# A change to a kernel

A Trainium2 kernel in raw Bass. Each change is traced through the code before it is run; then its result is given, and at the end why.

## The inputs

From the reference program:

~~~python
kernel_name = 'mk_macaron_d1_jaxref_r8_9a9d88'
~~~

The reference program's inputs, by name, type and shape:

~~~text
L0_attn_X: float32 [16, 256, 256]
L0_attn_Wq: float32 [256, 512]
L0_attn_Wk: float32 [256, 256]
L0_attn_Wv: float32 [256, 256]
L0_attn_Wo: float32 [512, 256]
L0_ffn_w_norm: float32 [256]
L0_ffn_w_router: float32 [256, 32]
L0_ffn_w_gate: float32 [32, 256, 176]
L0_ffn_w_up: float32 [32, 256, 176]
L0_ffn_w_down: float32 [32, 176, 256]
L0_ffn_sw_gate: float32 [256, 704]
L0_ffn_sw_up: float32 [256, 704]
L0_ffn_sw_down: float32 [704, 256]
L0_ffn_w_shared_gate: float32 [256, 1]
~~~

## The kernel

This version passes the check below. Parts that the changes do not touch are left out, as marked.

~~~python
from contextlib import ExitStack
import numpy as np
import concourse.bass as bass
from concourse import mybir
P = 128
F32 = mybir.dt.float32
F32R = mybir.dt.float32r
BF16 = mybir.dt.bfloat16
I32 = mybir.dt.int32
U32 = mybir.dt.uint32
ALU = mybir.AluOpType
ACT = mybir.ActivationFunctionType
AX = mybir.AxisListType
SEQS, SEQ, C = 16, 256, 256
T = SEQS * SEQ
KC = C // P
HEADS, KV_HEADS, HD = 16, 8, 32
REP = HEADS // KV_HEADS
E, TOPK, FE = 32, 4, 176
FS = 704
CAP = 128
LN_EPS, RMS_EPS = 1e-5, 1e-6
BLK = 512
NB = T // BLK
TJ = BLK // P
MT = 6
LAST = FS - 5 * P
GU = 2 * MT - 1
RW = E + 2
PAD = P
# ... lines 31 to 37 left out
HELD_X = 4
ZW = C + E
TILES = T // P
# ... lines 41 to 43 left out
class Stage:
    def __init__(self, signals):
        self.signals = signals
# ... lines 47 to 53 left out
def split_matmul(nc, out, w_hi, w_lo, x_hi, x_lo, first, last):
    nc.tensor.matmul(out, w_hi, x_hi, start=first, stop=False)
    nc.tensor.matmul(out, w_lo, x_hi, start=False, stop=False)
    return nc.tensor.matmul(out, w_hi, x_lo, start=False, stop=last)
class SharedWeights:
    def __init__(self, nc, m, ins, sb, sem):
        self.ins, self.m, self.nc = ins, m, nc
        self.gate = sb("raw_gate", [P, KC, FS], F32)
        self.up = sb("raw_up", [P, KC, FS], F32)
        self.down = sb("raw_down", [P, MT, C], F32)
        self.gu_loaded = sem("raw_gu_loaded")
        self.down_loaded = sem("raw_down_loaded")
        self.hi_made = sem("shared_hi_made")
# ... lines 67 to 82 stand in the diff
        self.gu_total = len(self.gu_splits)
# ... lines 84 to 104 stand in the diff
        dve.wait_ge(self.down_hi_made, 1)
        for hi, lo, raw in self.down_splits:
            dve.tensor_tensor(lo, raw, hi.bitcast(F32), ALU.subtract).then_inc(self.lo_made, 1)
        dve.tensor_copy(self.m.down_lo[LAST:P, MT - 1, :], self.m.zeros[LAST:P, 0:C]).then_inc(self.lo_made, 1)
class AttentionWeights:
    def __init__(self, nc, m, ins, sb, sem):
        self.ins, self.m = ins, m
# ... lines 112 to 114 left out
        self.loaded = sem("attention_loaded")
        self.hi_made = sem("attention_hi_made")
        self.splits = []
    def list_splits(self):
        m = self.m
        for k in range(KC):
            for group in range(2):
                for r in range(REP):
                    q = self.q[:, k, :].rearrange("p (g j r d) -> p g r j d", g=2, r=REP, d=HD)[:, group, r]
                    n = REP * group + r
                    hi = m.qk_hi[:, k, n, :].rearrange("p (j d) -> p j d", d=HD)
                    lo = m.qk_lo[:, k, n, :].rearrange("p (j d) -> p j d", d=HD)
# ... lines 127 to 130 left out
    def load_tables(self, sp):
# ... lines 132 to 138 left out
        for dst, src in loads:
            sp.dma_start(dst, src).then_inc(self.loaded, 16)
        self.n_loads = len(loads) + 3
    def load_projections(self, sp):
        for dst, name in ((self.q, "Wq"), (self.k, "Wk"), (self.v, "Wv")):
            sp.dma_start(dst[:], self.ins[name].rearrange("(k p) n -> p k n", p=P)).then_inc(self.loaded, 16)
    def high_part(self, act, n):
        if n == 0:
            act.wait_ge(self.loaded, 16 * self.n_loads)
        hi, lo, raw = self.splits[n]
        act.copy(hi, raw).then_inc(self.hi_made, 1)
    def low_part(self, dve, n):
        hi, lo, raw = self.splits[n]
        dve.wait_ge(self.hi_made, n + 1)
        dve.tensor_tensor(lo, raw, hi.bitcast(F32), ALU.subtract)
class Front:
    def __init__(self, nc, m, src, sb, sem):
        self.m, self.src = m, src
# ... lines 157 to 161 left out
        self.half = sb("half", [P, 2, TJ], F32)
# ... lines 163 to 175 left out
    def load(self, sp, b, q):
        sp.dma_start(self.x[:, q], self.src[bass.ds(b * BLK, BLK), :].rearrange("(j p) c -> p j c", p=P)
                     ).then_inc(self.x_loaded[q], 16)
    def step(self, dve, ins, apart=False):
# ... lines 180 to 185 left out
    def statistics(self, dve, b, q, n):
        dve.wait_ge(self.x_loaded[q], 16 * (n + 1))
        for j in range(TJ):
            ins = dve.bn_stats(self.stats[:, j, :], self.x[:, q, j, :])
        self.step(dve, ins, apart=True)
        for j in range(TJ):
            ins = dve.bn_aggr(self.moments[:, q, j, :], self.stats[:, j, :])
        self.step(dve, ins)
        var, var_in = self.moments[:, q, :, 1], self.var_in
        self.step(dve, dve.tensor_scalar(var_in[:, q, 0, :], var, LN_EPS, None, ALU.add))
        self.step(dve, dve.reciprocal(var_in[:, q, 1, :], var_in[:, q, 0, :]))
        self.step(dve, dve.tensor_tensor(var_in[:, q, 1, :], var_in[:, q, 1, :], var, ALU.mult))
        dve.tensor_scalar(var_in[:, q, 1, :], var_in[:, q, 1, :], RMS_EPS, None, ALU.add).then_inc(self.vars_ready, 1)
    def scales(self, pool, b, q):
        pool.wait_ge(self.vars_ready, b + 1)
        pool.tensor_tensor(self.rstd[:, q], self.var_in[:, q], self.m.neg_half[:], ALU.pow).then_inc(self.rstd_ready, 1)
        pool.tensor_scalar(self.back[:, q], self.moments[:, q, :, 0], -1.0, None, ALU.mult)
        pool.wait_ge(self.rstd_ready, b + 1)
        pool.tensor_tensor(self.z_scale[:, q], self.rstd[:, q, 0], self.rstd[:, q, 1], ALU.mult)
        pool.tensor_scalar(self.half[:, q], self.rstd[:, q, 0], 0.5, None, ALU.mult).then_inc(self.factors_ready, 1)
        pool.wait_ge(self.factors_ready, b + 1)
# ... lines 207 to 288 stand in the diff
        def sb(name, shape, dt, scope=ctx):
            return scope.enter_context(nc.sbuf_tensor(f"{name}_{tag}", shape, dt))
        def psum(name, shape):
            return ctx.enter_context(nc.psum_tensor(f"{name}_{tag}", shape, F32))
        signals = []
        begun = {}
        def sem(name, total=0):
            if name not in m.shared:
                m.shared[name] = (nc.alloc_semaphore(name=name), total)
                signals.append(m.shared[name][0])
                begun[signals[-1]] = 0
            else:
                begun[m.shared[name][0]] = m.shared[name][1]
            return m.shared[name][0]
        def reached(engine, signal, value):
            engine.wait_ge(signal, begun.get(signal, 0) + value)
# ... lines 305 to 309 left out
        LEAD = 18
# ... lines 311 to 319 left out
        gathered_rows = sb("rows", [P, HELD_ROWS, ZW], F32)
# ... lines 321 to 326 left out
        weights, attention_weights = None, None
        with ExitStack() as until_routed:
# ... lines 329 to 333 left out
            if attention_next:
                weights = SharedWeights(nc, m, ins, lambda name, shape, dt: sb(name, shape, dt, until_routed), sem)
# ... lines 336 to 348 left out
        base = sb("base", [P, HELD_X, TJ, C], F32)
# ... lines 350 to 369 left out
        silu = sb("silu", [P, 2, BLK], F32)
        act_gu = sb("act_gu", [P, 2, BLK], F32)
        a_hi = sb("a_hi", [P, MT, BLK], F32R)
# ... lines 373 to 380 stand in the diff
        base = [base[:, n] for n in range(HELD_X)] + [base_fourth[:]]
        back = [x[:, 0], x[:, 1], spare[:, 0], spare[:, 1]]
        zT = [psum(f"zT{k}", [P, BLK]) for k in range(KC)]
        small = psum("small", [P, BLK])
        logits = small[:, 0:TJ * RW].rearrange("p (j e) -> p j e", e=RW)
        upto = small[:, 256:256 + P]
# ... lines 387 to 417 left out
        gu_ready = sem("gu_ready", GU * NB)
        silu_ready = sem("silu_ready", MT * NB)
        prod_ready = sem("prod_ready", MT * NB)
        a_hi_ready = sem("a_hi_ready", MT * NB)
        a_lo_ready = sem("a_lo_ready", MT * NB)
# ... lines 423 to 456 left out
        def pieces_beside(e):
            first = LEAD + 2 * e + e // 2
# ... lines 459 to 479 left out
        def make_z(r, pieces=range(TJ)):
# ... lines 481 to 484 left out
            for j in pieces:
                nc.scalar.activation(z[:, q, j, :], x[:, q, j, :], ACT.Identity, bias=front.z_shift[:, q, j:j + 1],
                                     scale=front.z_scale[:, q, j:j + 1]).then_inc(z_ready, 1)
        def x_hi_parts(r):
# ... lines 489 to 491 left out
            for k in range(KC):
                reached(act, zT_ready, r * KC + k + 1)
                nc.scalar.activation(x_hi[h][:, k, :], zT[k][:], ACT.Copy, scale=m.w_norm[:, k:k + 1]).then_inc(hi_ready, 1)
        def x_lo_parts(r):
            for k in range(KC):
                reached(dve, hi_ready, r * KC + k + 1)
                dve.scalar_tensor_tensor(out=x_lo[held(r)][:, k, :], in0=zT[k][:], scalar=m.w_norm[:, k:k + 1],
                                         in1=x_hi[held(r)][:, k, :].bitcast(F32), op0=ALU.mult,
                                         op1=ALU.subtract).then_inc(lo_ready, 1)
        def input_split(pe):
            reached(pe, lo_ready, KC)
        def on_sync(sp, before, following):
# ... lines 504 to 511 left out
            def store_z(r):
                reached(sp, z_ready, TJ * (r + 1))
                sp.dma_start(block_rows(m.z_rows, r)[:, :, 0:C], z[:, r % 2]).then_inc(z_stored[r % 2], 16)
            def store_probs(r):
                reached(sp, probs_ready, r + 1)
                sp.dma_start(block_rows(m.z_rows, r)[:, :, C:ZW], probs[:, r % 2]).then_inc(probs_stored[r % 2], 16)
            def store_base(r):
                reached(sp, base_ready, TJ * (r + 1))
                sp.dma_start(block_rows(acc, r), base[held(r)]).then_inc(base_stored, 16)
            def store_out(b):
# ... lines 522 to 525 left out
                sp.dma_start(block_rows(acc, b), base[held(b)]).then_inc(out_stored[held(b)], 16)
# ... lines 527 to 544 left out
            def load_down(e):
                sp.dma_start(w_down[:, e % HELD_W, :, :], ins["w_down"][e].rearrange("(p k) n -> p k n", k=2)
                             ).then_inc(w_down_loaded[e % HELD_W], 16)
            def slot(b, f, r, s):
# ... lines 549 to 558 left out
                store_counts(r)
                if r == NB - 1:
                    load_ranks()
                if s is not None and s + 1 < NB:
# ... lines 563 to 568 stand in the diff
            if before:
                before.wait_stored(sp)
            if attention_weights:
                attention_weights.load_tables(sp)
# ... lines 573 to 579 left out
            for e in range(HELD_W):
                load_gate_up(e)
                load_down(e)
            for e in range(HELD_W, E):
# ... lines 584 to 586 left out
                load_down(e)
# ... lines 588 to 606 left out
        def on_gpsimd(pool, before, following):
            def make_base(r):
                q = r % 2
                reached(pool, front.scales_ready, r + 1)
                if MERGED <= r < NB - 1:
                    reached(pool, out_stored[held(r)], 16)
                for j in range(TJ):
                    pool.tensor_scalar(base[held(r)][:, j, :], x[:, q, j, :], front.base_scale[:, q, j:j + 1],
                                       front.base_shift[:, q, j:j + 1], ALU.mult, ALU.add).then_inc(base_ready, 1)
            def gather(e):
# ... lines 617 to 619 left out
                pool.indirect_dma_start(
                    out=gathered_rows[:, n, :], out_offset=None, in_=m.z_rows,
                    in_offset=bass.IndirectOffsetOnAxis(ap=slots[:, e:e + 1], axis=0),
                    bounds_check=last_row, oob_is_err=False).then_inc(gathered[n], 16)
            def add(e):
                at_least(pool, added, 16 * e)
                reached(pool, y_scaled, e + 1)
                pool.indirect_dma_start(
                    out=acc, out_offset=bass.IndirectOffsetOnAxis(ap=slots[:, e:e + 1], axis=0),
# ... lines 629 to 634 stand in the diff
            for r in range(1, NB - 2):
                if r > 1 or not before:
                    front.scales(pool, r, r % 2)
                make_base(r)
                if weights and r == 1:
                    weights.high_down(pool)
            for r in range(NB - 2, NB):
                front.scales(pool, r, r % 2)
            for r in range(NB - 2, NB):
                make_base(r)
            for q in range(2):
                reached(pool, z_stored[q], 16 * (NB // 2))
# ... lines 647 to 652 stand in the diff
            for e in range(E):
                add(e)
                if e + HELD_ROWS < E:
                    gather(e + HELD_ROWS)
        def on_tensor(pe, before, following):
            def turn_logits(r):
                reached(pe, lT_taken, r + 1)
                at_least(pe, counted, r)
                for j in range(TJ):
                    last = nc.tensor.transpose(logits[:, j, :], logitsT[0:RW, j * P:(j + 1) * P], m.ident[0:RW, 0:RW])
                last.then_inc(logits_ready, 1)
            def count(r):
                reached(pe, chosen_ready, r + 1)
                for j in range(TJ):
                    at = slice(j * E, (j + 1) * E)
                    for k in range(TOPK):
                        last = nc.tensor.matmul(upto[at, :], chosen[:, j * TOPK + k, :], m.upto[:], start=k == 0,
                                                stop=k == TOPK - 1)
                last.then_inc(pos_ready, 1)
            def tile_starts():
                reached(pe, counted, NB)
                reached(pe, rank_loaded, 16 * 4)
                nc.tensor.matmul(starts, m.earlier[:], rank[:, :, P - 1], start=True, stop=True).then_inc(starts_ready, 1)
            def find(r):
                reached(pe, in_tile_ready, 1)
                at_least(pe, lists_ready, r if r > 4 else r - 1)
                for n in range(4):
                    g, e = divmod(r * 4 + n, E8)
                    at = slice(g * TILES, (g + 1) * TILES)
                    last = nc.tensor.matmul(listed(r)[:, n, :], in_tile[at, e, :], rank[at, e, :], start=True, stop=True)
                last.then_inc(listed_ready, 1)
# ... lines 684 to 690 stand in the diff
                    elif (c - behind) % 2 == 0:
                        reached(pe, silu_ready, b * MT + (c - behind) // 2 + 1)
                    else:
                        reached(pe, prod_ready, b * MT + (c - behind) // 2 + 1)
                last = split_matmul(nc, gu_bank(b, c)[:], m.gu_hi[:, k, c, :], m.gu_lo[:, k, c, :],
# ... lines 696 to 698 left out
            def down_proj(b, j, mts):
                bank = down_bank(b, j)
                if mts[0] == 0:
# ... lines 702 to 707 left out
                    if weights and b == 0 and j == 0:
                        reached(pe, weights.lo_made, weights.total)
                at = slice(j * P, (j + 1) * P)
# ... lines 711 to 812 left out
            def turn_products(e):
                reached(pe, prod_done, e + 1)
                reached(pe, xT_copied, min(e + 2, E))
                for k in range(2):
                    last = nc.tensor.transpose(prodT_ps[:, k, :], prod[:, e % 2, k:FE:2], m.ident[:])
# ... lines 818 to 825 left out
                for k in range(2):
                    last = nc.tensor.matmul(y_ps, prodT[:, e % 2, k, :], w_down[:, n, k, :], start=k == 0, stop=k == 1)
                last.then_inc(y_ready, 1)
# ... lines 829 to 835 stand in the diff
                slot(b, *ROUTES[b])
            lead()
            turn_rows(0)
# ... lines 839 to 854 left out
        def on_scalar(act, before, following):
            def take_logits(r):
                reached(act, lT_ready, r + 1)
                at_least(act, logits_ready, r)
                nc.scalar.copy(logitsT[0:RW, :], zT[0][0:RW, :]).then_inc(lT_taken, 1)
            def exponentials(r):
# ... lines 861 to 865 left out
                nc.scalar.activation(warm[:], m.w_norm[:, 0:1], ACT.Silu).then_inc(warmed, 1)
            def silu_of(b, mt):
# ... lines 868 to 872 left out
                else:
                    nc.scalar.activation(silu[LAST:P, mt % 2, :], bank[0:LAST, :], ACT.Silu).then_inc(silu_ready, 1)
            def a_hi_part(b, mt):
# ... lines 876 to 878 left out
                nc.scalar.copy(a_hi[rows_, mt, :], act_gu[rows_, mt % 2, :]).then_inc(a_hi_ready, 1)
# ... lines 880 to 929 left out
            def followup(p):
                if p < LAST_PIECE:
                    b, i = piece_of(p)
                    if i < GU * HALVES and i % 4 == 1:
# ... lines 934 to 945 left out
                at_least(act, added, 16 * (e - HELD_Y + 1))
                nc.scalar.activation(y[:, e % HELD_Y, :], y_ps, ACT.Copy,
                                     scale=gathered_rows[:, e % HELD_ROWS, C + e:C + e + 1]).then_inc(y_scaled, 1)
# ... lines 949 to 958 stand in the diff
            for b in range(1, MERGED):
                slot(b, *ROUTES[b])
            for p in range(0, LEAD):
# ... lines 962 to 974 left out
        def on_vector(dve, before, following):
            def step(ins_, apart=False):
                front.step(dve, ins_, apart)
            def statistics(r):
                if r < NB:
                    front.statistics(dve, r, r % 2, r // 2)
# ... lines 981 to 1011 left out
            def take_counts(r):
                reached(dve, pos_ready, r + 1)
                at_least(dve, counts_stored[r % 2], 16 * (r // 2))
                dve.tensor_copy(counts[:, r % 2, :], upto).then_inc(counted, 1)
# ... lines 1016 to 1026 left out
            def list_tiles():
# ... lines 1028 to 1030 left out
                dve.tensor_copy(rank[:, :, P - 1], m.tile_f[:].to_broadcast([P, E8])).then_inc(in_tile_ready, 1)
            def list_experts(r):
# ... lines 1033 to 1042 left out
                dve.scalar_tensor_tensor(out=slots[:, r * 4:(r + 1) * 4], in0=token[:, s], scalar=-float(P),
                                         in1=local[:, s], op0=ALU.add, op1=ALU.add).then_inc(lists_ready, 1)
# ... lines 1045 to 1055 left out
            def a_lo_part(b, mt):
                reached(dve, a_hi_ready, b * MT + mt + 1)
                if mt < MT - 1:
                    dve.tensor_tensor(a_lo[:, mt, :], act_gu[:, mt % 2, :], a_hi[:, mt, :].bitcast(F32),
                                      ALU.subtract).then_inc(a_lo_ready, 1)
                else:
                    dve.tensor_tensor(a_hi[LAST:P, mt, :], act_gu[0:LAST, mt % 2, :], a_hi[0:LAST, mt, :].bitcast(F32),
                                      ALU.subtract).then_inc(a_lo_ready, 1)
            def outputs(b, half):
# ... lines 1065 to 1072 left out
                for j in (2 * half, 2 * half + 1):
                    if b < MERGED or b == NB - 1:
                        under = base[h] if b < MERGED else back[b - MERGED]
                        dve.scalar_tensor_tensor(out=base[h][:, j, :], in0=down_bank(b, j), scalar=half_gate[:, b, j:j + 1],
                                                 in1=under[:, j, :], op0=ALU.mult, op1=ALU.add).then_inc(out_ready, 1)
# ... lines 1078 to 1080 left out
            def combine(b):
                reached(dve, reloaded[b - MERGED], 16)
                dve.tensor_tensor(base[held(b)], base[held(b)], back[b - MERGED], ALU.add).then_inc(combined, 1)
# ... lines 1084 to 1162 left out
            def followup(p):
# ... lines 1164 to 1168 left out
                if 1 <= p <= LAST_PIECE:
# ... lines 1170 to 1177 left out
                    for half in range(2):
                        if i == ends[half]:
                            outputs(b, half)
            def copy_rows(e):
                reached(dve, xT_ready, e + 1)
                at_least(dve, gu_done, e - 1)
                for k in range(KC):
                    last = dve.tensor_scalar(xT[:, e % 2, k, :], xT_ps[:, k, :], m.w_norm_pairs[:, k:k + 1], None,
# ... lines 1186 to 1192 left out
                reached(dve, prodT_ready, e + 1)
                at_least(dve, y_ready, e - 1)
                dve.tensor_copy(prodT[:, e % 2], prodT_ps).then_inc(prodT_copied, 1)
# ... lines 1196 to 1205 stand in the diff
            lead()
            copy_rows(0)
            for e in range(E):
                if e + 1 < E:
                    copy_rows(e + 1)
                first, *middle, last_piece = pieces_beside(e)
                followup(first)
# ... lines 1213 to 1233 left out
        stage.on_sync, stage.on_gpsimd, stage.on_tensor = on_sync, on_gpsimd, on_tensor
        stage.on_scalar, stage.on_vector = on_scalar, on_vector
        stage.two_banks_taken, stage.all_banks_taken = two_banks_taken, all_banks_taken
        stage.turn, stage.make_z, stage.x_hi_parts, stage.x_lo_parts = turn, make_z, x_hi_parts, x_lo_parts
        stage.front, stage.input_split = front, input_split
        return stage
def attention(nc, m, src, dst, before):
    ctx = ExitStack()
    with ctx:
        def sb(name, shape, dt):
            return ctx.enter_context(nc.sbuf_tensor(f"{name}_at", shape, dt))
        def psum(name, shape):
            return ctx.enter_context(nc.psum_tensor(f"{name}_at", shape, F32))
        signals = []
        def sem(name):
            signals.append(nc.alloc_semaphore(name=f"{name}_at"))
            return signals[-1]
        QT = SEQ // P
# ... lines 1252 to 1254 left out
        JH = 4
# ... lines 1256 to 1330 left out
        sp, pe, act, pool, dve = nc.sync, nc.tensor, nc.scalar, nc.gpsimd, nc.vector
        def load_norm(sp, b):
            q = b % HELD
            at_least(sp, stored[q], 16 * (b // HELD))
            sp.dma_start(xn[:, q], seq_rows(src, b)).then_inc(xn_loaded[q], 16)
# ... lines 1336 to 1346 left out
        def project(b, q, n, halves=(0, 1)):
# ... lines 1348 to 1353 left out
            for c in halves:
                for k in range(KC):
# ... lines 1356 to 1359 left out
                    else:
                        at = slice(c * P, (c + 1) * P)
# ... lines 1362 to 1392 left out
        def denominators(b, g):
            pe.wait_ge(summed, b * GROUPS + g + 1)
            at_least(pe, den_taken, b * GROUPS + g)
            for of_both in (False, True):
                for j in range(JH):
                    if of_both:
                        weights = both[:, g, j]
                    else:
                        weights = probs[:, QT * g, j].rearrange("p (r s) -> p r s", r=REP)[:, :, 0:P]
                    at = slice(of_both * P, (of_both + 1) * P)
# ... lines 1403 to 1405 left out
        def output(b):
# ... lines 1407 to 1409 left out
            for t in range(QT):
                for g in range(GROUPS):
                    if t == 0 and g == 1:
                        pe.wait_ge(y_lo_ready, b * GROUPS + GROUPS)
                    for r in range(REP):
                        at = slice(r * SEQ + t * P, r * SEQ + (t + 1) * P)
# ... lines 1416 to 1419 left out
        def tensor_slot(b, q, behind=True, ahead=True, further=True, following=None):
# ... lines 1421 to 1458 left out
        def aT_hi_part(b):
            act.wait_ge(aT_ready, b + 1)
            at_least(act, piece_ready, 4 * b)
            nc.scalar.copy(aT_hi[:], pj[0][:]).then_inc(aT_hi_ready, 1)
        def copy_v(b, q):
            act.wait_ge(piece_ready, 4 * b + 4)
            at_least(act, pv_done, UNITS * (b - 1))
            nc.scalar.copy(v[:, q], pj[PIECE_BANK[3]][:]).then_inc(v_copied, 1)
# ... lines 1467 to 1478 left out
        def take_values(b, g):
# ... lines 1480 to 1483 left out
            nc.scalar.copy(pv_sb[:, g, :], pv[:]).then_inc(taken, 1)
        def y_hi_part(b, g):
            act.wait_ge(y_ready, b * GROUPS + g + 1)
            at_least(act, out_ready, b)
            nc.scalar.copy(y_hi[:, g, :], y[:, g, :]).then_inc(y_hi_ready, 1)
        def scalar_slot(b, q, held, behind=True, ahead=True, further=True, following=None):
# ... lines 1490 to 1516 left out
        def root(b):
            pool.wait_ge(var_ready, b + 1)
            at_least(pool, a_ready, b)
            pool.tensor_tensor(rstd[:], var_in[:], m.neg_half[:, 0, 0:QT], ALU.pow).then_inc(rstd_ready, 1)
# ... lines 1521 to 1528 left out
        def rope_sum(b, q, n):
            c = 2 * ((n - 1) % PIECES)
            pool.wait_ge(sin_done, b * PIECES + n + 1)
            pool.tensor_tensor(roped[:, q, c:c + 2, :], by_cos[:, n], by_sin[:, n], ALU.add).then_inc(roped_ready, 1)
        def causal(b, u):
# ... lines 1534 to 1536 left out
            pool.affine_select(out=diag, in_=diag, compare_op=ALU.is_ge, fill=m.zero_reg, base=0,
                               pattern=[[0, JH], [0, REP], [1, P]], channel_multiplier=-1).then_inc(probs_ready, 1)
# ... lines 1539 to 1556 left out
        def statistics(b):
            q = b % HELD
            at_least(dve, shift_ready, b)
            dve.wait_ge(xn_loaded[q], 16 * (b // HELD + 1))
            for t in range(QT):
                ins = dve.bn_stats(stats[:, t, :], xn[:, q, t, :])
            ins.then_inc(stat, 1)
            wait_apart(dve, stat, b * 2 + 1, marks)
            for t in range(QT):
                ins = dve.bn_aggr(moments[:, t, :], stats[:, t, :])
            ins.then_inc(stat, 1)
            dve.wait_ge(stat, b * 2 + 2)
            dve.tensor_scalar(var_in[:], moments[:, :, 1], LN_EPS, None, ALU.add).then_inc(var_ready, 1)
        def aT_lo_part(b):
            dve.wait_ge(aT_hi_ready, b + 1)
            dve.tensor_tensor(aT_lo[:], pj[0][:], aT_hi[:].bitcast(F32), ALU.subtract).then_inc(aT_lo_ready, 1)
# ... lines 1573 to 1579 left out
        def add_tiles(b, g):
# ... lines 1581 to 1584 left out
            first = probs[:, QT * g].rearrange("p j (r s) -> p j r s", r=REP)[:, :, :, P:SEQ]
# ... lines 1586 to 1606 left out
        def vector_slot(b, following=None):
            behind, ahead, further = b > 0, b + 1 < SEQS, b + 2 < SEQS
# ... lines 1609 to 1705 left out
        def on_sync(sp, before, following):
            for b in range(SEQS):
                if b == SEQS - 4:
                    for n in range(2 * BLK // SEQ):
                        sp.wait_ge(stored[n], 16)
                    for n in range(2):
                        following.front.load(sp, n, n)
                store(b)
                if b + HELD < SEQS:
                    load_norm(sp, b + HELD)
        def on_tensor(pe, before, following):
            before.two_banks_taken(pe)
            tensor_slot(0, 0, behind=False)
            with pe.Fori(0, SEQS // 2 - 2) as i:
                for q in range(2):
                    tensor_slot(i * 2 + (q + 1), 1 - q)
            tensor_slot(SEQS - 3, 1)
            tensor_slot(SEQS - 2, 0, further=False)
            tensor_slot(SEQS - 1, 1, ahead=False, further=False, following=following)
        def on_scalar(act, before, following):
            scalar_slot(0, 0, 2, behind=False)
            nc.scalar.copy(o_hi[:], m.o[:]).then_inc(o_hi_ready, 1)
            with act.Fori(0, (SEQS - 4) // HELD) as i:
                for n in range(1, HELD + 1):
                    scalar_slot(i * HELD + n, n % 2, (n + 2) % HELD)
            scalar_slot(SEQS - 3, 1, (SEQS - 1) % HELD)
            scalar_slot(SEQS - 2, 0, 0, further=False, following=following)
            scalar_slot(SEQS - 1, 1, 0, ahead=False, further=False, following=following)
        def on_gpsimd(pool, before, following):
            m.zero_reg = pool.to_reg(0.0)
            root(0)
            root(1)
            for n in range(PIECES):
                rope_sin(0, n)
                rope_sum(0, 0, n)
            gpsimd_slot(0, 0)
            with pool.Fori(0, SEQS // 2 - 2) as i:
                for q in range(2):
                    gpsimd_slot(i * 2 + (q + 1), 1 - q)
            gpsimd_slot(SEQS - 3, 1)
            gpsimd_slot(SEQS - 2, 0, further=False, following=following)
            gpsimd_slot(SEQS - 1, 1, ahead=False, further=False, following=following)
        def on_vector(dve, before, following):
            vector_slot(0)
            dve.wait_ge(o_hi_ready, 1)
            dve.tensor_tensor(o_lo[:], m.o[:], o_hi[:].bitcast(F32), ALU.subtract).then_inc(o_lo_ready, 1)
            for b in range(1, SEQS - 2):
                vector_slot(b)
            for b in range(SEQS - 2, SEQS):
                vector_slot(b, following)
# ... lines 1756 to 1763 left out
        stage.on_sync, stage.on_gpsimd, stage.on_tensor = on_sync, on_gpsimd, on_tensor
        stage.on_scalar, stage.on_vector = on_scalar, on_vector
        return stage
def build(nc, ins, out):
    m = Memory()
    ctx = ExitStack()
    with ctx:
        def sb(name, shape, dt):
            return ctx.enter_context(nc.sbuf_tensor(name, shape, dt))
        m.gu_hi = sb("gu_hi", [P, KC, GU, P], F32R)
        m.gu_lo = sb("gu_lo", [P, KC, GU, P], F32R)
        m.down_hi = sb("down_hi", [P, MT, C], F32R)
        m.down_lo = sb("down_lo", [P, MT, C], F32R)
        m.router_hi = sb("router_hi", [P, KC, P], F32R)
        m.router_lo = sb("router_lo", [P, KC, P], F32R)
# ... lines 1779 to 1783 left out
        m.w_norm = sb("w_norm", [P, KC], F32)
        m.w_norm_pairs = sb("w_norm_pairs", [P, KC], F32)
        m.zeros = sb("zeros", [P, ZW], F32)
        m.cos = sb("cos", [P, SEQ], F32)
        m.sin = sb("sin", [P, SEQ], F32)
        m.ident = sb("ident", [P, P], F32)
        m.upto = sb("upto", [P, P], BF16)
        m.earlier = sb("earlier", [P, P], BF16)
        m.slot_f = sb("slot_f", [P, P], F32)
        m.part_f = sb("part_f", [P, 1], F32)
        m.pad_f = sb("pad_f", [P, 1], F32)
        m.tile_f = sb("tile_f", [P, 1], F32)
        m.ones_f = sb("ones_f", [P, HD], F32)
        m.neg_half = sb("neg_half", [P, 2, TJ], F32)
        m.iota_e = sb("iota_e", [P, E], F32)
        m.z_rows = nc.dram_tensor("z_rows", [T + PAD, ZW], F32, kind="Internal").ap()
        m.counts = nc.dram_tensor("counts", [TILES, E, P], BF16, kind="Internal").ap()
        m.acc1 = nc.dram_tensor("acc1", [T + PAD, C], F32, kind="Internal").ap()
        m.x2 = nc.dram_tensor("x2", [T, C], F32, kind="Internal").ap()
        m.acc2 = out
        m.shared = {}
        def run(*stages):
            in_order = list(zip(stages, (None, *stages), (*stages[1:], None)))
            with nc.Block() as block:
                @block.sync
                def _(sp):
                    for stage, before, following in in_order:
                        stage.on_sync(sp, before, following)
                @block.gpsimd
                def _(pool):
                    for stage, before, following in in_order:
                        stage.on_gpsimd(pool, before, following)
                @block.tensor
                def _(pe):
                    for stage, before, following in in_order:
                        stage.on_tensor(pe, before, following)
                @block.scalar
                def _(act):
                    for stage, before, following in in_order:
                        stage.on_scalar(act, before, following)
                @block.vector
                def _(dve):
                    for stage, before, following in in_order:
                        stage.on_vector(dve, before, following)
        def tools(stack, signals, tag):
            def sem(name):
                signals.append(nc.alloc_semaphore(name=f"{name}_{tag}"))
                return signals[-1]
            return lambda name, shape, dt: stack.enter_context(nc.sbuf_tensor(f"{name}_{tag}", shape, dt)), sem
        fronts = Stage([])
        with ExitStack() as first:
            front = Front(nc, m, ins["X"], *tools(first, fronts.signals, "f1"))
            ffn_before = ffn(nc, m, "1", m.acc1, front, ins, attention_next=True)
        with ExitStack() as second:
            front = Front(nc, m, m.x2, *tools(second, fronts.signals, "f2"))
# ... lines 1839 to 1854 left out
def kernel(**inputs):
# ... lines 1856 to 1861 left out
    ins = {name: nc.dram_tensor(f"in_{name}", a.shape, mybir.dt.from_np(a.dtype), kind="ExternalInput").ap()
# ... lines 1863 to 1867 left out
~~~

## The check

Each version is built for the chip and then run in the instruction-level simulator with its race detector on. The run must end, and the outputs must be finite and agree with the reference within bounds. A version can fail by a data race, a semaphore race, a deadlock, NaN or inf, wrong values, a read of memory that it has not written, or a refusal by the build. The simulator fills memory that was never written with NaN and refuses most reads of bytes that still belong to an earlier tile.

## Change 1, to the kernel above

~~~diff
--- before.py
+++ after.py
@@ -67,16 +67,12 @@
         self.down_hi_made = sem("shared_down_hi_made")
         self.lo_made = sem("shared_lo_made")
         self.gu_splits, self.down_splits = [], []
-        g, u = self.gate[:], self.up[:]
-        for c in range(GU):
-            mt = c // 2
-            if mt < MT - 1:
-                src = (g, u)[c % 2][:, :, mt * P:(mt + 1) * P]
-                self.gu_splits.append((m.gu_hi[:, :, c, :], m.gu_lo[:, :, c, :], src))
-            else:
-                for half, src in enumerate((g, u)):
-                    at = slice(half * LAST, (half + 1) * LAST)
-                    self.gu_splits.append((m.gu_hi[:, :, c, at], m.gu_lo[:, :, c, at], src[:, :, mt * P:FS]))
+        for half, raw in enumerate((self.gate[:], self.up[:])):
+            for mt in range(MT - 1):
+                c = 2 * mt + half
+                self.gu_splits.append((m.gu_hi[:, :, c, :], m.gu_lo[:, :, c, :], raw[:, :, mt * P:(mt + 1) * P]))
+            at = slice(half * LAST, (half + 1) * LAST)
+            self.gu_splits.append((m.gu_hi[:, :, GU - 1, at], m.gu_lo[:, :, GU - 1, at], raw[:, :, (MT - 1) * P:FS]))
         self.down_splits.append((m.down_hi[:, 0:MT - 1, :], m.down_lo[:, 0:MT - 1, :], self.down[:, 0:MT - 1, :]))
         self.down_splits.append((m.down_hi[0:LAST, MT - 1, :], m.down_lo[0:LAST, MT - 1, :],
                                  self.down[0:LAST, MT - 1, :]))
@@ -84,21 +80,23 @@
         self.total = self.gu_total + len(self.down_splits) + 1
     def load_gate(self, sp):
         sp.dma_start(self.gate[:], self.ins["sw_gate"].rearrange("(k p) f -> p k f", p=P)).then_inc(self.gu_loaded, 16)
-    def load_rest(self, sp):
+    def load_up(self, sp):
         sp.dma_start(self.up[:], self.ins["sw_up"].rearrange("(k p) f -> p k f", p=P)).then_inc(self.gu_loaded, 16)
+    def load_down(self, sp):
         sp.dma_start(self.down[:, 0:MT - 1, :], self.ins["sw_down"][0:(MT - 1) * P, :].rearrange("(c p) n -> p c n", p=P)
                      ).then_inc(self.down_loaded, 16)
         for at in (slice(0, LAST), slice(LAST, P)):
             sp.dma_start(self.down[at, MT - 1, :], self.ins["sw_down"][(MT - 1) * P:FS, :]).then_inc(self.down_loaded, 16)
-    def high_gate_up(self, act):
-        act.wait_ge(self.gu_loaded, 32)
-        for hi, lo, raw in self.gu_splits:
+    def high_gate_up(self, act, first, behind):
+        act.wait_ge(self.gu_loaded, 16 if behind <= MT else 32)
+        for hi, lo, raw in self.gu_splits[first:behind]:
             act.copy(hi, raw).then_inc(self.hi_made, 1)
     def high_down(self, pool):
         pool.wait_ge(self.down_loaded, 48)
         pool.tensor_copy(self.m.down_hi[:], self.down[:]).then_inc(self.down_hi_made, 1)
-    def low_gate_up(self, dve):
-        for n, (hi, lo, raw) in enumerate(self.gu_splits):
+    def low_gate_up(self, dve, first, behind):
+        for n in range(first, behind):
+            hi, lo, raw = self.gu_splits[n]
             dve.wait_ge(self.hi_made, n + 1)
             dve.tensor_tensor(lo, raw, hi.bitcast(F32), ALU.subtract).then_inc(self.lo_made, 1)
     def low_down(self, dve):
@@ -207,82 +205,85 @@
         pool.tensor_tensor(self.z_shift[:, q], self.back[:, q], self.z_scale[:, q], ALU.mult)
         pool.tensor_tensor(self.base_shift[:, q], self.back[:, q], self.half[:, q], ALU.mult)
         pool.tensor_scalar(self.base_scale[:, q], self.half[:, q], 1.0, None, ALU.add).then_inc(self.scales_ready, 1)
-def setup(nc, m, ins, front, weights, scratch):
-    ctx = ExitStack()
-    with ctx:
-        def sem(name):
-            return ctx.enter_context(nc.semaphore(name))
-        raw_router = scratch[:, 0, 0:KC * P].rearrange("p (k n) -> p k n", k=KC)
-        zeros = m.zeros
-        whole = scratch[:, 1, :].bitcast(I32)
-        iota_i, slot_i = whole[:, 0:E], whole[:, P:2 * P]
-        part_i, tile_i = whole[:, 2 * P:2 * P + 1], whole[:, 3 * P:3 * P + 1]
-        tile_made = sem("tile_made")
-        loaded = sem("setup_loaded")
-        made = sem("setup_made")
-        cleared = sem("setup_cleared")
-        hi_made = sem("setup_hi_made")
-        with nc.Block() as block:
-            @block.sync
-            def _(sp):
-                sp.wait_ge(made, 1)
-                sp.dma_start(raw_router[:, :, 0:E], ins["w_router"].rearrange("(k p) n -> p k n", p=P)).then_inc(loaded, 16)
-                sp.dma_start(raw_router[:, :, E:E + 1], ins["w_sgate"].rearrange("(k p) n -> p k n", p=P),
-                             allow_slow_non_contiguous=True).then_inc(loaded, 16)
-                for k in range(KC):
-                    sp.dma_start(m.w_norm[:, k:k + 1], ins["w_norm"][k * P:(k + 1) * P].rearrange("(p a) -> p a", a=1),
-                                 allow_slow_non_contiguous=True).then_inc(loaded, 16)
-                sp.dma_start(m.w_norm_pairs[:], ins["w_norm"].rearrange("(p k) -> p k", k=KC)).then_inc(loaded, 16)
-                front.load(sp, 0, 0)
-                weights.load_gate(sp)
-                front.load(sp, 1, 1)
-                weights.load_rest(sp)
-                sp.wait_ge(made, 2)
-                for rows in (m.z_rows, m.acc1, m.acc2):
-                    sp.dma_start(rows[T:T + PAD, :], zeros[:, 0:rows.shape[1]]).then_inc(cleared, 16)
-                sp.wait_ge(cleared, 3 * 16)
-                sp.wait_ge(loaded, (3 + KC) * 16)
-            @block.gpsimd
-            def _(pool):
-                pool.memset(raw_router, 0.0).then_inc(made, 1)
-                pool.memset(zeros[:], 0.0).then_inc(made, 1)
-                pool.iota(iota_i, [[1, E]], base=0, channel_multiplier=0).then_inc(made, 1)
-                pool.iota(slot_i, [[1, P]], base=0, channel_multiplier=0).then_inc(made, 1)
-                pool.iota(part_i, [[0, 1]], base=0, channel_multiplier=1).then_inc(made, 1)
-                pool.memset(m.ident[:], 0.0).then_inc(made, 1)
-                pool.memset(m.upto[:], 1.0).then_inc(made, 1)
-                pool.memset(m.earlier[:], 0.0).then_inc(made, 1)
-                pool.memset(m.neg_half[:], -0.5).then_inc(made, 1)
-                pool.memset(m.ones_f[:], 1.0).then_inc(made, 1)
-                pool.wait_ge(made, 10)
-                for g in range(4):
-                    at = slice(g * TILES, (g + 1) * TILES)
-                    pool.memset(m.earlier[at, at], 1.0).then_inc(made, 1)
-                pool.wait_ge(made, 14)
-                pool.affine_select(out=m.ident[:], in_=m.ident[:], compare_op=ALU.not_equal, fill=1.0, base=0,
-                                   pattern=[[-1, P]], channel_multiplier=1)
-                pool.affine_select(out=m.upto[:], in_=m.upto[:], compare_op=ALU.is_ge, fill=0.0, base=0,
-                                   pattern=[[1, P]], channel_multiplier=-1)
-                pool.affine_select(out=m.earlier[:], in_=m.earlier[:], compare_op=ALU.is_gt, fill=0.0, base=0,
-                                   pattern=[[1, P]], channel_multiplier=-1)
-                front.scales(pool, 0, 0)
-            @block.scalar
-            def _(act):
-                act.wait_ge(loaded, (3 + KC) * 16)
-                act.copy(m.router_hi[:], raw_router).then_inc(hi_made, 1)
-            @block.vector
-            def _(dve):
-                dve.wait_ge(made, 5)
-                dve.tensor_copy(m.iota_e[:], iota_i)
-                dve.tensor_copy(m.slot_f[:], slot_i)
-                dve.tensor_copy(m.part_f[:], part_i)
-                dve.tensor_scalar(m.pad_f[:], part_i, T + 1.0, None, ALU.add)
-                dve.tensor_scalar(tile_i, part_i, TILES - 1, None, ALU.bitwise_and).then_inc(tile_made, 1)
-                dve.wait_ge(tile_made, 1)
-                dve.tensor_scalar(m.tile_f[:], tile_i, 1.0, None, ALU.add)
-                dve.wait_ge(hi_made, 1)
-                dve.tensor_tensor(m.router_lo[:], raw_router, m.router_hi[:].bitcast(F32), ALU.subtract)
-                front.statistics(dve, 0, 0, 0)
+def setup(nc, m, ins, front, weights, scratch, sem):
+    raw_router = scratch[:, 0, 0:KC * P].rearrange("p (k n) -> p k n", k=KC)
+    zeros = m.zeros
+    whole = scratch[:, 1, :].bitcast(I32)
+    iota_i, slot_i = whole[:, 0:E], whole[:, P:2 * P]
+    part_i, tile_i = whole[:, 2 * P:2 * P + 1], whole[:, 3 * P:3 * P + 1]
+    tile_made = sem("tile_made")
+    loaded = sem("setup_loaded")
+    made = sem("setup_made")
+    cleared = sem("setup_cleared")
+    hi_made = sem("setup_hi_made")
+    constants = sem("constants")
+    router_made = sem("router_made")
+    def on_sync(sp):
+        sp.wait_ge(made, 1)
+        sp.dma_start(raw_router[:, :, 0:E], ins["w_router"].rearrange("(k p) n -> p k n", p=P)).then_inc(loaded, 16)
+        sp.dma_start(raw_router[:, :, E:E + 1], ins["w_sgate"].rearrange("(k p) n -> p k n", p=P),
+                     allow_slow_non_contiguous=True).then_inc(loaded, 16)
+        for k in range(KC):
+            sp.dma_start(m.w_norm[:, k:k + 1], ins["w_norm"][k * P:(k + 1) * P].rearrange("(p a) -> p a", a=1),
+                         allow_slow_non_contiguous=True).then_inc(loaded, 16)
+        sp.dma_start(m.w_norm_pairs[:], ins["w_norm"].rearrange("(p k) -> p k", k=KC)).then_inc(loaded, 16)
+        front.load(sp, 0, 0)
+        weights.load_gate(sp)
+        front.load(sp, 1, 1)
+        weights.load_up(sp)
+        weights.load_down(sp)
+        sp.wait_ge(made, 2)
+        for rows in (m.z_rows, m.acc1, m.acc2):
+            sp.dma_start(rows[T:T + PAD, :], zeros[:, 0:rows.shape[1]]).then_inc(cleared, 16)
+    def on_gpsimd(pool):
+        pool.memset(raw_router, 0.0).then_inc(made, 1)
+        pool.memset(zeros[:], 0.0).then_inc(made, 1)
+        pool.iota(iota_i, [[1, E]], base=0, channel_multiplier=0).then_inc(made, 1)
+        pool.iota(slot_i, [[1, P]], base=0, channel_multiplier=0).then_inc(made, 1)
+        pool.iota(part_i, [[0, 1]], base=0, channel_multiplier=1).then_inc(made, 1)
+        pool.memset(m.ident[:], 0.0).then_inc(made, 1)
+        pool.memset(m.upto[:], 1.0).then_inc(made, 1)
+        pool.memset(m.earlier[:], 0.0).then_inc(made, 1)
+        pool.memset(m.neg_half[:], -0.5).then_inc(made, 1)
+        pool.memset(m.ones_f[:], 1.0).then_inc(made, 1)
+        pool.wait_ge(made, 10)
+        for g in range(4):
+            at = slice(g * TILES, (g + 1) * TILES)
+            pool.memset(m.earlier[at, at], 1.0).then_inc(made, 1)
+        pool.wait_ge(made, 14)
+        pool.affine_select(out=m.ident[:], in_=m.ident[:], compare_op=ALU.not_equal, fill=1.0, base=0,
+                           pattern=[[-1, P]], channel_multiplier=1).then_inc(constants, 1)
+        pool.affine_select(out=m.upto[:], in_=m.upto[:], compare_op=ALU.is_ge, fill=0.0, base=0,
+                           pattern=[[1, P]], channel_multiplier=-1).then_inc(constants, 1)
+        pool.affine_select(out=m.earlier[:], in_=m.earlier[:], compare_op=ALU.is_gt, fill=0.0, base=0,
+                           pattern=[[1, P]], channel_multiplier=-1).then_inc(constants, 1)
+        front.scales(pool, 0, 0)
+    def on_scalar(act):
+        act.wait_ge(loaded, (3 + KC) * 16)
+        act.copy(m.router_hi[:], raw_router).then_inc(hi_made, 1)
+    def on_vector(dve):
+        dve.wait_ge(made, 5)
+        dve.tensor_copy(m.iota_e[:], iota_i)
+        dve.tensor_copy(m.slot_f[:], slot_i)
+        dve.tensor_copy(m.part_f[:], part_i)
+        dve.tensor_scalar(m.pad_f[:], part_i, T + 1.0, None, ALU.add)
+        dve.tensor_scalar(tile_i, part_i, TILES - 1, None, ALU.bitwise_and).then_inc(tile_made, 1)
+        dve.wait_ge(tile_made, 1)
+        dve.tensor_scalar(m.tile_f[:], tile_i, 1.0, None, ALU.add)
+        dve.wait_ge(hi_made, 1)
+        dve.tensor_tensor(m.router_lo[:], raw_router, m.router_hi[:].bitcast(F32), ALU.subtract).then_inc(router_made, 1)
+        front.statistics(dve, 0, 0, 0)
+    def on_tensor(pe):
+        pe.wait_ge(constants, 3)
+    def router_split(pe):
+        pe.wait_ge(router_made, 1)
+    def rows_cleared(pool):
+        pool.wait_ge(cleared, 3 * 16)
+    begin = Stage([])
+    begin.on_sync, begin.on_gpsimd, begin.on_tensor = on_sync, on_gpsimd, on_tensor
+    begin.on_scalar, begin.on_vector = on_scalar, on_vector
+    begin.router_split, begin.rows_cleared = router_split, rows_cleared
+    return begin
 def ffn(nc, m, tag, acc, front, ins, attention_next=False):
     ctx = ExitStack()
     with ctx:
@@ -373,8 +374,7 @@
         a_lo = sb("a_lo", [P, MT - 1, BLK], F32R)
         rank = sb("rank", [P, E8, P], BF16)
         absent = sb("absent", [P, 2, 4], F32)
-        if attention_next:
-            setup(nc, m, ins, front, weights, act_gu)
+        begin = setup(nc, m, ins, front, weights, act_gu, sem) if attention_next else None
         spare = w_gu[:].rearrange("p n a k f -> p (n a k f)")[:, 0:2 * TJ * C].rearrange("p (q j c) -> p q j c", q=2, j=TJ)
         x_hi = [x_hi[:, n] for n in range(HELD_X - 1)] + [x_hi_third[:], x_hi_fourth[:]]
         x_lo = [x_lo[:, n] for n in range(HELD_X - 1)] + [x_lo_third[:], x_lo_fourth[:]]
@@ -563,6 +563,8 @@
                     store_z(s + 1)
                 store_probs(r)
                 store_out(b)
+            if begin:
+                begin.on_sync(sp)
             store_z(0)
             load_x(2)
             store_z(1)
@@ -629,6 +631,8 @@
                     in_=y[:, e % HELD_Y, :], in_offset=None, compute_op=ALU.add,
                     bounds_check=last_row, oob_is_err=True).then_inc(added, 16)
             last_row = pool.to_reg(T + PAD - 1)
+            if begin:
+                begin.on_gpsimd(pool)
             if before:
                 before.last_output(pool)
             make_base(0)
@@ -647,6 +651,8 @@
                 reached(pool, probs_stored[q], 16 * (NB // 2))
             for b in range(MERGED):
                 reached(pool, out_stored[held(b)], 16)
+            if begin:
+                begin.rows_cleared(pool)
             for e in range(HELD_ROWS):
                 gather(e)
             reached(pool, base_stored, 16 * (NB - MERGED))
@@ -684,7 +690,7 @@
             def gate_up(b, c, k):
                 if k == 0:
                     if weights and b == 0:
-                        reached(pe, weights.lo_made, c + 1 if c < GU - 1 else weights.gu_total)
+                        reached(pe, weights.lo_made, MT + c // 2 + 1)
                     behind = 3 if b < MERGED else 2
                     if c < behind:
                         at_least(pe, prod_ready, MT * b)
@@ -829,7 +835,9 @@
             if before:
                 slot_behind(*ROUTES[0])
             else:
+                begin.on_tensor(pe)
                 turn(0)
+                begin.router_split(pe)
                 router(0)
                 slot(0, *ROUTES[0])
             for b in range(1, MERGED):
@@ -949,10 +957,12 @@
             if before:
                 slot_behind(*ROUTES[0])
             else:
+                begin.on_scalar(act)
+                weights.high_gate_up(act, 0, MT)
                 make_z(0)
+                weights.high_gate_up(act, MT, MT + 3)
                 x_hi_parts(0)
-                if weights:
-                    weights.high_gate_up(act)
+                weights.high_gate_up(act, MT + 3, 2 * MT)
                 take_logits(0)
                 make_z(1)
                 slot(0, *ROUTES[0])
@@ -1196,10 +1206,12 @@
             if before:
                 slot_behind(*ROUTES[0])
             else:
+                begin.on_vector(dve)
+                weights.low_gate_up(dve, 0, MT)
                 statistics(1)
+                weights.low_gate_up(dve, MT, MT + 3)
                 x_lo_parts(0)
-                if weights:
-                    weights.low_gate_up(dve)
+                weights.low_gate_up(dve, MT + 3, 2 * MT)
                 slot(0, *ROUTES[0])
             for b in range(1, MERGED):
                 slot(b, *ROUTES[b])
~~~

### Trace

**Step 1. The hunks, in order.**
- `gu_splits` is reordered: six gate entries, then six up entries. It touches `m.gu_hi`, `m.gu_lo` and raw `gate`/`up`.
- `load_rest` splits into `load_up` and `load_down`. `high_gate_up` and `low_gate_up` take ranges. The wait on `gu_loaded` becomes 16 or 32.
- `setup` loses its own Block and returns a `Stage`. New semaphores are `constants` and `router_made`; the end-of-Block waits on `loaded` and `cleared` go, and `cleared` moves to the gpsimd engine.
- `ffn` calls `setup(..., act_gu, sem)` and each engine runs its part inline.
- `gate_up` waits for `lo_made` at `MT + c // 2 + 1`.
- The scalar and vector engines call three ranges: 0 to 6, 6 to 9, 9 to 12.

**Step 2. Split order against the tensor wait.** Does each `c` wait for the entry that makes it? With MT=6 and GU=11, gate `mt` (0..4) is entry mt, the gate tail is entry 5, up `mt` is entry 6+mt, and the up tail is entry 11.
- c=0 waits for 7, and entry 0 is included.
- c=1 waits for 7, and entry 6 is the seventh.
- c=5 has mt=2, waits for 9, and entry 8 is the ninth.
- c=10 waits for 12, which includes both tails.

The tail columns are `slice(0, 64)` and `slice(64, 128)` of c=10, as in the old code. `lo_made` comes only from the vector engine, in order, and each low part waits `hi_made` at n+1. The counts agree, and `down_proj` still waits for `weights.total`, 12+2+1.

**Step 3. Removed Block: the constants.** Who orders `m.ident`, `m.upto` and `m.earlier` before the tensor engine reads them? Each `affine_select` now increments `constants`, and `pe.wait_ge(constants, 3)` needs all three. They were filled under `made`, awaited at 14 by the gpsimd engine. That closes it, for later tensor reads as well.

`router_hi` and `router_lo`: the scalar engine waits `loaded` at 5*16=80. The DMAs on it are two router loads, two `w_norm` columns and one pairs load, five in all, so 80 is the full total. The copy raises `hi_made`, the vector engine waits for it and raises `router_made`, and the tensor engine waits for that before `router(0)`. `w_norm` and `w_norm_pairs` reach the vector engine through the same `hi_made`, before `x_lo_parts(0)`.

**Step 4. Constants the vector engine writes for itself.** `iota_e`, `slot_f`, `part_f`, `pad_f` and `tile_f` are written without increments of their own. The Trainium skill's Vector engine page says the drain alone does not make a read after write safe. However, `front.statistics(dve, 0, 0, 0)` follows and holds `step` calls, whose printed use is a signal with a wait (the body of `step` is left out). A later in-order completion awaited there covers these earlier writes. `m.zeros` in `low_down` is covered by the wait for `made` at 5, since its memset is the second increment.

**Step 5. The scratch in `act_gu`.** May a product overwrite `raw_router` or the iotas too early? `raw_router` is read by the scalar copy and the vector subtraction. The tensor work that leads to products of block 0 comes after `router_made`. The gpsimd writes are covered by `made` at 5, and the DMA writes by `loaded` at 80. The product lines are left out; nothing printed writes there earlier.

**Step 6. Cleared rows.** The sync engine issues three DMAs on `cleared`. The gpsimd engine now waits for 48 before the first `gather(e)`, and the accumulating adds come after that. 48 is the full total, so a partial fill cannot meet it. Zeros are ready by `made` at 2 on the sync engine, in gpsimd order.

**Step 7. Progress of the interleaved order.** Can the engines wait in a ring?
- Scalar: `loaded`, router copy, entries 0..5, `make_z(0)`, entries 6..8, `x_hi_parts(0)`, entries 9..11.
- Vector: `hi_made` of setup, `statistics(0)`, low 0..5, `statistics(1)`, low 6..8, `x_lo_parts(0)`, low 9..11.
- `make_z(0)` needs gpsimd `scales(0)`, which needs `statistics(0)`, which precedes low 0. Low 0..5 needs high 0..5, which precede `make_z(0)`.
- `x_hi_parts(0)` needs the tensor turn of z, which needs `constants` and `make_z(0)`.
- Low 6..8 needs high 6..8, ahead of `x_hi_parts(0)`.
- `x_lo_parts(0)` needs `x_hi_parts(0)`.

No cycle appears. The sync engine issues the weight loads with only `made` at 1 ahead of them.

**Step 8. The partial wait on `gu_loaded`.** `load_gate` does `sp.dma_start(self.gate[:], ...).then_inc(self.gu_loaded, 16)` and `load_up` does the same for `self.up[:]` on the same semaphore. On the sync engine the order is `front.load(sp, 0, 0)`, `weights.load_gate(sp)`, `front.load(sp, 1, 1)`, `weights.load_up(sp)`. No wait stands between the two weight loads, so both can be in flight.

The scalar engine calls `weights.high_gate_up(act, 0, MT)`: `behind` is 6, so `act.wait_ge(self.gu_loaded, 16 if behind <= MT else 32)` waits for 16. Then `act.copy(hi, raw)` reads `self.gate`. Which increments can make up that 16?

The skill's DMA page says that a DMA's increments are posted by up to 16 engines that finish independently, that completion is not FIFO per issuing engine, and that when two DMAs in flight share one semaphore a wait for the first multiple can pass before the first has fully landed. For instance, ten engine increments of the gate load and six of the up load reach 16 while six gate shares are outstanding. The issue order on the sync queue does not remove this, and `front.load` between them is not a wait.

The old code waited for 32, the whole total, where a mix is impossible. The 32 waits of the second and third calls (`behind` 9 and 12) remain sound. No earlier wait on the scalar engine covers the gate: `loaded` counts other DMAs only.

**Step 9. Do other waits of this kind stand in the printed code?** `x_loaded[q]` is one semaphore per slot, as are `w_down_loaded[...]` and `gathered[n]`. `down_loaded` is waited at its total of 48, and `rank_loaded` at 64. The gate wait at 16 is thus a new kind of wait here.

**Step 10. Names and semaphores.** `setup` now takes `sem` of `ffn`, which returns the existing semaphore when a name is already in `m.shared`. No printed name equals `constants`, `router_made`, `tile_made` or the `setup_` names; the full list is left out. The second stage has `begin` None, and all new calls there are guarded or lie in the branch without `before`.

**Step 11. Weighing.** Counts, constants, clearing and progress hold as printed. The wait for 16 on `gu_loaded` can be met by increments of either the gate or the up load, and it guards the first copies of the run. A checker of semaphores should name that wait first. The consequent unordered read of `gate` is the same fault seen as a data race, and wrong values would need an unlucky schedule. The forecast is a semaphore race, with some doubt as to whether the simulator treats loads of one queue as finishing in order.

Verdict before the run: it fails with a semaphore race (chance of passing: 17 in 100).

### Result

The version failed with a semaphore race.

~~~text
SemaphoreRace: Activation (I-7049) waits for semaphore $108 raw_gu_loaded >= 16, which can be met by SP (I-59) (incremented it to 16) and also by SP (I-61) (incremented it to 32): on hardware the wait may pass after either.
~~~

## Trying a fix

Step 8 found it: I-7049 is the first `high_gate_up` wait for 16 on `raw_gu_loaded`; I-59 and I-61 are the gate and up loads. A repair must separate their counts without delaying either load, so `load_up` gets its own semaphore.

~~~diff
--- before.py
+++ after.py
@@ -63,4 +63,5 @@
         self.down = sb("raw_down", [P, MT, C], F32)
         self.gu_loaded = sem("raw_gu_loaded")
+        self.up_loaded = sem("raw_up_loaded")
         self.down_loaded = sem("raw_down_loaded")
         self.hi_made = sem("shared_hi_made")
@@ -82,5 +83,5 @@
         sp.dma_start(self.gate[:], self.ins["sw_gate"].rearrange("(k p) f -> p k f", p=P)).then_inc(self.gu_loaded, 16)
     def load_up(self, sp):
-        sp.dma_start(self.up[:], self.ins["sw_up"].rearrange("(k p) f -> p k f", p=P)).then_inc(self.gu_loaded, 16)
+        sp.dma_start(self.up[:], self.ins["sw_up"].rearrange("(k p) f -> p k f", p=P)).then_inc(self.up_loaded, 16)
     def load_down(self, sp):
         sp.dma_start(self.down[:, 0:MT - 1, :], self.ins["sw_down"][0:(MT - 1) * P, :].rearrange("(c p) n -> p c n", p=P)
@@ -89,5 +90,5 @@
             sp.dma_start(self.down[at, MT - 1, :], self.ins["sw_down"][(MT - 1) * P:FS, :]).then_inc(self.down_loaded, 16)
     def high_gate_up(self, act, first, behind):
-        act.wait_ge(self.gu_loaded, 16 if behind <= MT else 32)
+        act.wait_ge(self.gu_loaded if behind <= MT else self.up_loaded, 16)
         for hi, lo, raw in self.gu_splits[first:behind]:
             act.copy(hi, raw).then_inc(self.hi_made, 1)
~~~

Each semaphore now counts one DMA, and 16 is its full total. Entries 0 to 5 read only gate and entries 6 to 11 only up, so the waits cover every raw read. One more semaphore is used. A left-out wait for 32 on `gu_loaded` would hang, though none is likely. The larger doubt is a second fault hidden by this one, from removing the Block around `setup`; the printed orders show none. Chance of passing: 82 in 100.

The patched version passed the check.

The pass confirms that the wait at 16 on the gate load was the only fault that this check reports. No left-out line hung on 32, the guess that the forecast named. The patch cures the fault: each load has its own full total, and no order between the loads is added. It costs one more semaphore. Separate counts are not the only sound repair, although the try says that a repair must have them: a wait for 32 in all three calls would also be sound and would delay neither load, but it would hold the gate copies until the up load has landed. The patched version was not run on a chip.

## Why change 1 failed

The rule is in the Trainium skill's DMA page: with two DMAs in flight on one semaphore, a wait for the first multiple can pass on a mix of their engine increments. The increments of the up load are ordered neither after the wait for 16 nor after the increments of the gate load. On a chip `act.copy` may then read parts of `gate` that have not landed; that was not run. Before change 1 the printed wait asked for 32, the whole total of both loads.

The trace in hindsight. The forecast was right, and step 8 decided it. Step 11's doubt, whether the simulator takes loads of one queue as finishing in order, is settled: it counts either increment as able to meet the wait. Step 11's phrase "the first copies of the run" is loose: as step 7 lists, the router copy comes before them in the scalar queue. The recounts hold: `loaded` 5 × 16 = 80, `cleared` 48, c=0 and c=1 wait for 7, c=5 for 9, c=10 for 12, total 15.

Step 4 rested on the left-out body of `step`, step 5 on left-out product lines, and step 10 on unprinted semaphore names; the patched version, which keeps those parts, raised no complaint there in the simulator.

To carry over. When a wait asks for only a part of what several DMAs add to a shared semaphore, check each increment that the wait does not count. It is safe if it is ordered after the wait, or after the increments that the wait counts. If it is ordered after neither, the wait does not identify which transfer has landed.
